# A change to a kernel

A Trainium2 kernel in raw Bass for eight cores. Each change is traced through the code before it is run; then its result is given, and at the end why.

## The inputs

From the reference program:

~~~python
kernel_name = 'mk_adj_resnorm_d1_adj_256_c655f7'
_drawn_inputs = setup_inputs
def setup_inputs(seed: int = 0):
    np.random.seed(seed)
    _w = jnp.asarray
    def _rec_inputs():
        import jax
        import jax.numpy as jnp
        _gk = jax.random.key(seed)
        x = -0.0005207 + 1.001 * jax.random.normal(jax.random.fold_in(_gk, 1), (8, 2048, 256), jnp.float32)
        _a = jax.random.bernoulli(jax.random.fold_in(_gk, 2), 0.015625, (8, 2048, 2048))
        _a = jnp.logical_or(_a, jnp.swapaxes(_a, -1, -2))
        _a = jnp.logical_or(_a, jnp.eye(2048, dtype=bool))
        adj = _a.astype(jnp.int32)
        return x, adj
    x, adj = _rec_inputs()
    def _L0_gnn_setup():
        import jax, jax.numpy as jnp
        import numpy as np
        NEG_INF = -1000000000.0
        LRELU_ALPHA = 0.2
        key = jax.random.key(seed)
        k1, k2, k3, k4, k5 = jax.random.split(key, 5)
        B, N, Din, H, F = (8, 1024, 256, 4, 64)
        X = jax.random.normal(k1, (B, N, Din), dtype=jnp.float32)
        A = jax.random.randint(k2, (B, N, N), 0, 2).astype(jnp.int32)
        W = jax.random.normal(k3, (Din, H * F), dtype=jnp.float32) * np.sqrt(2.0 / (Din + H * F))
        a_src = jax.random.normal(k4, (H, F), dtype=jnp.float32) * np.sqrt(2.0 / (1 + F))
        a_dst = jax.random.normal(k5, (H, F), dtype=jnp.float32) * np.sqrt(2.0 / (1 + F))
        return {'X': X, 'A': A, 'W': W, 'a_src': a_src, 'a_dst': a_dst}
    _L0_gnn_all = _L0_gnn_setup()
    _L0_gnn_in = {k: v for k, v in _L0_gnn_all.items() if k in ('W', 'a_src', 'a_dst', )}
    del _L0_gnn_all
    return {
        "x": x,
        "adj": adj,
        "L0_gnn_W": _L0_gnn_in["W"],
        "L0_gnn_a_src": _L0_gnn_in["a_src"],
        "L0_gnn_a_dst": _L0_gnn_in["a_dst"],
    }
def setup_inputs(seed=0):
    import zlib
    import numpy as np
    out = dict(_drawn_inputs(seed))
    spreads = {}
    factors = {}
    for name, (base, spread) in spreads.items():
        noise = np.random.default_rng([zlib.crc32(name.encode()), seed]).standard_normal(out[name].shape)
        drawn = base * np.exp(spread * noise) if base else spread * noise
        out[name] = jnp.asarray(drawn.astype(out[name].dtype))
    for name, factor in factors.items():
        out[name] = (out[name] * factor).astype(out[name].dtype)
    return out
~~~

## The kernel

This version passes the check below. Parts that the changes do not touch are left out, as marked.

~~~python
import numpy as np
import concourse.bass as bass
from concourse import mybir
from contextlib import ExitStack
F32, F16 = mybir.dt.float32, mybir.dt.float16
# ... lines 6 to 12 stand in the diff
    P = 128
    DC = D // P
    NJ = N // P
    HALF = N // 2
    NI = HALF // P
    NU = 2 * H
    CJ = 4
    NCH = NJ // CJ
    M = NU * NCH
    C = F + 1
    V = 2 * C
    NBANKS = 8
    SLOTS = 4
    UNIT_BANKS = 2 * NI // SLOTS
    FIRST_AUX = 6
# ... lines 28 to 33 stand in the diff
    SBR = 3
    SLOPE = 0.2
    ONE = 8
    ONES = ONE * 0x01010101
    BIG = float(2.0 ** 100)
# ... lines 39 to 42 left out
    H1 = 2
    P1 = SD + H1 * F
# ... lines 45 to 51 stand in the diff
    x_tiles = x.rearrange("(t p) d -> p t d", p=P)
    out_tiles = out.rearrange("(t p) d -> p t d", p=P)
    adj_tiles = adjT.rearrange("(t p) i -> t p i", p=P)
    ctx = ExitStack()
    with ctx:
        def sb(name, shape, dt):
            return ctx.enter_context(nc.sbuf_tensor(name, shape, dt))
        def pb(name, shape, dt):
            return ctx.enter_context(nc.psum_tensor(name, shape, dt))
        def sem(name):
            return ctx.enter_context(nc.semaphore(name))
        adj_in = sb("adj_in", [P, ARING, HALF], I32)
        adj_code = sb("adj_code", [P, 2, NJ, HALF], U8)
        sign = sb("sign", [P, SRING, CJ, HALF], U8)
        pos = sb("pos", [P, RING, CJ, HALF], U8)
        neg = sb("neg", [P, RING, CJ, HALF], U8)
        s_bc = sb("s_bc", [P, SBR, HALF], F32)
        xT_sb = sb("xT_sb", [P, DC, N], F32)
        w_aug = sb("w_aug", [P, DC, SD + D], F32)
        wh = sb("wh", [P, H, NJ, C], F32)
# ... lines 72 to 78 stand in the diff
        top_row = sb("top_row", [H, 1], F32)
        top_diag = sb("top_diag", [H, H], F32)
        squares = sb("squares", [P, H + NX], F32)
        x_square = sb("x_square", [P, 1], F32)
        w_square = sb("w_square", [P, H], F32)
        w_top = sb("w_top", [P, H], F32)
        w_inv = sb("w_inv", [P, H], F32)
# ... lines 86 to 88 left out
        edge_n = sb("edge_n", [P, 2, H, NJ], F32)
        lift = sb("lift", [P, H, NJ], F32)
        x_mean = sb("x_mean", [P, 2, DC], F32)
        fold = sb("fold", [P, H, C], F32)
        ones = sb("ones", [P, P], F32)
# ... lines 94 to 97 left out
        id32 = sb("id32", [P, P], F32)
# ... lines 99 to 102 left out
        expo = sb("expo", [P, 2, NI, F], F32)
# ... lines 104 to 107 left out
        half_power = sb("half_power", [P, H], F32)
        rstd = sb("rstd", [P, NJ], F32)
# ... lines 110 to 116 stand in the diff
        x_sum = expo[:, :, :, :].rearrange("p a t f -> p (a t f)").rearrange("p (c n) -> p c n", c=DC)
        res = xT_sb[:, :, :].rearrange("p c n -> p (c n)").rearrange("p (t d) -> p t d", d=D)
# ... lines 119 to 128 stand in the diff
            return UNIT_BANKS * (u % 2) + 2 * g + it // SLOTS
        def slot_of(u, it, g):
            first = it % SLOTS * C
            return banks[:, bank_of(u, it, g), first:first + C]
        def bank_sums(u, lo, hi, g):
            return banks[:, bank_of(u, lo, g), 0:(hi - lo) * C].rearrange("p (t c) -> p t c", c=C)
        def unit_sums(u, g):
            first = bank_of(u, 0, g)
# ... lines 137 to 148 stand in the diff
        res_loaded = [sem(f"res_loaded{i}") for i in range(2)]
        out_stored = sem("out_stored")
        consts_made = sem("consts_made")
# ... lines 152 to 158 stand in the diff
        sd_kept = sem("sd_kept")
        wh1_kept = sem("wh1_kept")
# ... lines 161 to 164 left out
        xsum_steps = sem("xsum_steps")
        tops_made = sem("tops_made")
# ... lines 167 to 169 left out
        factor_steps = sem("factor_steps")
        squares_made = sem("squares_made")
        squares_shared = sem("squares_shared")
        square_steps = sem("square_steps")
        w_top_made = sem("w_top_made")
        w_inv_steps = sem("w_inv_steps")
        xmean_steps = sem("xmean_steps")
        exps_made = sem("exps_made")
        mean_made = sem("mean_made")
        fold_made = sem("fold_made")
# ... lines 180 to 189 stand in the diff
        pos_made = sem("pos_made")
        neg_made = sem("neg_made")
# ... lines 192 to 201 left out
        out_by_scalar = sem("out_by_scalar")
        shift_made = sem("shift_made")
# ... lines 204 to 238 stand in the diff
            def load_adj(n):
                if n >= ARING:
                    sp.wait_ge(adj_coded, n - ARING + 1)
                half, t = n // NJ, n % NJ
                sp.dma_start(adj_in[:, n % ARING, :], adj_tiles[t, :, half * HALF:(half + 1) * HALF]
                             ).then_inc(adj_loaded[n % ARING], 16)
            def load_s(u):
                half, h = of_unit(u)
                if u >= SBR:
                    sp.wait_ge(scalar_signs, NCH * (u - SBR + 1))
                    sp.wait_ge(vector_signs, vsigns(NCH * (u - SBR + 1) - 1))
                sp.dma_start(s_bc[:, u % SBR, :],
                             s_rows[h:h + 1, half * HALF:(half + 1) * HALF].to_broadcast([P, HALF])
                             ).then_inc(s_loaded[u % SBR], 16)
            def load_res(half):
                sp.dma_start(res[:, half * NI:(half + 1) * NI, :], x_tiles[:, half * NI:(half + 1) * NI, :]
# ... lines 255 to 278 stand in the diff
            load_res(0)
            for n in range(NJ, NJ + ARING):
                load_adj(n)
# ... lines 282 to 291 left out
            for t in range(0, NI, 2):
                sp.wait_ge(out_made, t + 2)
                sp.dma_start(out_tiles[:, t:t + 2, :], res[:, t:t + 2, :]).then_inc(out_stored, 16)
            for g, (lo, hi) in enumerate(END):
                sp.wait_ge(out_by_scalar, min(hi, END_SCALAR))
                if hi > END_SCALAR:
                    sp.wait_ge(out_made, NI + hi - END_SCALAR)
                sp.dma_start(out_tiles[:, NI + lo:NI + hi, :], res[:, NI + lo:NI + hi, :]).then_inc(out_stored, 16)
# ... lines 300 to 333 stand in the diff
            pool.memset(one_row[:, :], 1.0).then_inc(consts_made, 1)
            pool.memset(zeros[:, :], 0.0).then_inc(consts_made, 1)
# ... lines 336 to 357 stand in the diff
        @block.scalar
        def _(act):
            def keep_proj1(b):
                n = min(PB, NJ - PB * b)
                src = acc[:, b, 0:n * P1].rearrange("p (t c) -> p t c", c=P1)
                act.wait_ge(proj1_made, b + 1)
                act.activation(sd[:, :, PB * b:PB * b + n], src[:, :, 0:SD].rearrange("p t c -> p c t"), ACT.Copy
                               ).then_inc(sd_kept, 1)
                act.activation(wh[:, 0:H1, PB * b:PB * b + n, 0:F],
                               src[:, :, SD:P1].rearrange("p t (h f) -> p h t f", f=F), ACT.Copy).then_inc(wh1_kept, 1)
            def keep_sbc(i):
                act.wait_ge(sbc_made, i + 1)
                act.activation(s_bc[:, 0, i * 512:(i + 1) * 512], s_spread[:, i, :], ACT.Copy).then_inc(sbc_kept, 1)
            def keep_proj2(r):
                act.wait_ge(proj2_made, r + 1)
                act.activation(wh[:, H1:H, 2 * r:2 * r + 2, 0:F],
                               aux[:, (r + 1) % 2, 0:2 * P2].rearrange("p (t h f) -> p h t f", t=2, f=F), ACT.Copy
                               ).then_inc(wh_kept, 1)
            def signs(m, lo=0, hi=CJ):
                u, c = m // NCH, m % NCH
# ... lines 378 to 384 stand in the diff
                    act.wait_ge(pos_made, m - SRING + 1)
                    act.wait_ge(neg_made, m - SRING + 1)
                for i in range(lo, min(hi, ON_SCALAR[m])):
                    a = act.activation(sign[:, m % SRING, i, :].bitcast(F8), s_bc[:, u % SBR, :], ACT.Relu,
# ... lines 389 to 405 stand in the diff
            def square(i, src, scale):
                n = src.shape[-1]
                if i:
                    act.wait_ge(squares_made, i)
# ... lines 410 to 454 stand in the diff
                signs(m)
                if u < H - 1 and c >= 2:
# ... lines 457 to 459 left out
                if m == NCH:
# ... lines 461 to 463 left out
            def end_exp(g):
                lo, hi = END[g]
                act.wait_ge(heads_made, U + 1 + g)
                act.activation(expo[:, U % 2, lo:hi, :], head[:, U % 2, lo:hi, :], ACT.Exp).then_inc(elu_exp, 1)
# ... lines 468 to 477 left out
        def _(dve):
            def code(n):
                half, t = n // NJ, n % NJ
                dve.wait_ge(adj_loaded[n % ARING], 16 * (n // ARING + 1))
                dve.tensor_scalar(adj_code[:, half, t, :], adj_in[:, n % ARING, :], 0.0, float(ONE),
                                   ALU.is_gt, ALU.mult).then_inc(adj_coded, 1)
            def signs(m):
                u, c = m // NCH, m % NCH
                h = u % H
                if ON_SCALAR[m] == CJ:
                    return
                if m == 0:
                    dve.wait_ge(sbc_kept, 2)
                elif u:
                    dve.wait_ge(s_loaded[u % SBR], 16 * (u // SBR + (u % SBR != 0)))
                if m >= SRING:
                    dve.wait_ge(pos_made, m - SRING + 1)
                    dve.wait_ge(neg_made, m - SRING + 1)
                for i in range(ON_SCALAR[m], CJ):
                    dve.tensor_scalar(sign[:, m % SRING, i, :], s_bc[:, u % SBR, :],
                                      neg_d[:, h, CJ * c + i:CJ * c + i + 1], float(ONE), ALU.is_gt, ALU.mult
                                      ).then_inc(vector_signs, 1)
            def pos_mask(m):
                half, c = m // NCH // H, m % NCH
                dve.wait_ge(adj_coded, NJ * half + CJ * (c + 1))
                dve.wait_ge(scalar_signs, m + 1)
                if vsigns(m):
                    dve.wait_ge(vector_signs, vsigns(m))
                if m >= RING:
                    dve.wait_ge(sums_added, NI * (m - RING + 1))
                dve.tensor_tensor(words(pos[:, m % RING, :, :]), words(sign[:, m % SRING, :, :]),
                                  words(adj_code[:, half, CJ * c:CJ * (c + 1), :]), ALU.bitwise_and
                                  ).then_inc(pos_made, 1)
            def neg_mask(m):
                half, c = m // NCH // H, m % NCH
# ... lines 513 to 540 stand in the diff
                dve.wait_ge(sums_added, NI * NCH * (u + 1))
                if u == 0:
                    dve.wait_ge(fold_added, 1)
                    dve.wait_ge(exps_made, 3)
                dve.tensor_tensor(by_bank(row[:, u % 2, :, :]), unit_sums(u, 0),
                                  by_bank(lift[:, h, half * NI:(half + 1) * NI].unsqueeze(2).to_broadcast([P, NI, C])),
                                  ALU.mult).then_inc(sums_lifted, 1)
            def join_sums(u):
                dve.wait_ge(sums_lifted, u + 1)
                dve.tensor_tensor(by_bank(row[:, u % 2, :, :]), by_bank(row[:, u % 2, :, :]), unit_sums(u, 1),
                                  ALU.add).then_inc(rows_made, 1)
            def make_recip(u):
                dve.wait_ge(rows_made, u + 1)
                dve.reciprocal(recip[:, u % 2, :], row[:, u % 2, :, F]).then_inc(recip_steps, 1)
# ... lines 555 to 564 left out
            def res_of(u):
                half, h = of_unit(u)
                return res[:, half * NI:(half + 1) * NI, h * F:(h + 1) * F]
            def add_exp(u):
                dve.wait_ge(res_loaded[u // H], 16)
                dve.wait_ge(elu_exp, u + 1)
                dve.scalar_tensor_tensor(res_of(u), expo[:, u % 2, :, :], 1.0, res_of(u), ALU.min, ALU.add
                                         ).then_inc(elu_steps, 1)
            def add_head(u):
# ... lines 574 to 606 stand in the diff
            dve.tensor_tensor(shifted[:, :, :], d, D_bc, ALU.subtract).then_inc(factor_steps, 1)
            dve.tensor_tensor(above[:, 0, :, :], s, D_bc, ALU.add).then_inc(factor_steps, 1)
            dve.wait_ge(w_top_made, 1)
# ... lines 610 to 651 stand in the diff
            signs(NCH)
            dve.wait_ge(mean_made, 1)
            dve.tensor_tensor(fold[:, :, 0:F], aux[:, 1, 0:D].rearrange("p (h f) -> p h f", f=F),
                              w_inv[:, :].unsqueeze(2).to_broadcast([P, H, F]), ALU.mult).then_inc(fold_made, 1)
            dve.wait_ge(fold_made, 2)
            for i in range(3):
# ... lines 658 to 660 left out
                dve.tensor_scalar(fold_part[:, i, :, :], rest, 1.0, None, ALU.mult).then_inc(fold_split, 1)
# ... lines 662 to 666 left out
            def norm_stats(t, part=None):
                cols = slice(0, D) if part is None else (slice(0, EARLY), slice(EARLY, D))[part]
                dve.bn_stats(stats[:, t % NI, part or 0, :], res[:, t, cols]).then_inc(norm_steps, 1)
# ... lines 670 to 674 left out
            def norm_out(t):
                dve.tensor_scalar(res[:, t, :], res[:, t, :], moments[:, t, 0:1], rstd[:, t:t + 1],
                                  ALU.subtract, ALU.mult).then_inc(out_made, 1)
# ... lines 678 to 680 left out
            for m in range(NCH, M):
# ... lines 682 to 719 left out
                if m in (NCH * (H + 2), NCH * (H + 2) + 1):
                    part = m - NCH * (H + 2)
# ... lines 722 to 726 left out
            def end_lift(g):
                lo, hi = END[g]
                dve.wait_ge(sums_added, NI * (M - 1) + hi)
                dve.tensor_tensor(row[:, U % 2, lo:hi, :], bank_sums(U, lo, hi, 0),
                                  lift[:, H - 1, NI + lo:NI + hi].unsqueeze(2).to_broadcast([P, hi - lo, C]),
                                  ALU.mult).then_inc(sums_lifted, 1)
            def end_join(g):
                lo, hi = END[g]
                dve.wait_ge(sums_lifted, U + g + 1)
                dve.tensor_tensor(row[:, U % 2, lo:hi, :], row[:, U % 2, lo:hi, :], bank_sums(U, lo, hi, 1),
                                  ALU.add).then_inc(rows_made, 1)
            def end_recip(g):
                rows = slice(*END[g])
                dve.wait_ge(rows_made, U + g + 1)
                dve.reciprocal(recip[:, U % 2, rows], row[:, U % 2, rows, F]).then_inc(recip_steps, 1)
# ... lines 742 to 746 left out
            def end_head(g):
                rows = slice(*END[g])
                dve.wait_ge(recip_steps, 2 * U + 2 * g + 2)
                dve.tensor_tensor(head[:, U % 2, rows, :], row[:, U % 2, rows, 0:F],
                                  recip_w[:, U % 2, rows].unsqueeze(2).to_broadcast([P, END[g][1] - END[g][0], F]),
                                  ALU.mult).then_inc(heads_made, 1)
            def end_rows(g):
                return res[:, NI + END[g][0]:NI + END[g][1], (H - 1) * F:D]
            def end_add_exp(g):
                dve.wait_ge(elu_exp, U + g + 1)
                dve.scalar_tensor_tensor(end_rows(g), expo[:, U % 2, slice(*END[g]), :], 1.0, end_rows(g),
                                         ALU.min, ALU.add).then_inc(elu_steps, 1)
            def end_add_head(g):
                dve.wait_ge(elu_steps, 2 * U + 2 * g + 1)
                dve.scalar_tensor_tensor(end_rows(g), head[:, U % 2, slice(*END[g]), :], 0.0, end_rows(g),
                                         ALU.max, ALU.add).then_inc(elu_steps, 1)
# ... lines 763 to 779 left out
            def end_shift(g):
                lo, hi = END[g]
                dve.wait_ge(rstd_made, 2 + g)
                dve.scalar_tensor_tensor(shift[:, lo:hi], moments[:, NI + lo:NI + hi, 0], -1.0, rstd[:, NI + lo:NI + hi],
                                         ALU.mult, ALU.mult).then_inc(shift_made, 1)
# ... lines 785 to 816 left out
        def _(pe):
            def project1(t):
                for c in range(DC):
                    m = pe.matmul(p1_of(t), xT_sb[:, c, t * P:(t + 1) * P], w_aug[:, c, 0:P1],
                                  start=(c == 0), stop=(c == DC - 1))
# ... lines 822 to 831 stand in the diff
                    pe.wait_ge(wh_kept, r - 1)
                for k in range(2):
                    t = 2 * r + k
                    for c in range(DC):
                        m = pe.matmul(aux[:, (r + 1) % 2, k * P2:(k + 1) * P2], xT_sb[:, c, t * P:(t + 1) * P],
                                      w_aug[:, c, P1:SD + D], start=(c == 0), stop=(c == DC - 1))
                m.then_inc(proj2_made, 1)
            def open_chunk(m):
# ... lines 840 to 849 stand in the diff
            def add_fold(u, part, start):
                for i in range(3):
                    m = pe.matmul(bank_sums(u, part * SLOTS, (part + 1) * SLOTS, 1), one_row[0:1, :],
                                  fold_part[0:1, i, u % H, :].unsqueeze(1).to_broadcast([1, SLOTS, C]),
# ... lines 854 to 864 left out
            def add_sums(m, it):
                u, c = m // NCH, m % NCH
                for g, mask in enumerate((pos, neg)):
                    for k in range(CJ):
                        j = CJ * c + k
                        for lo in (0, C):
                            i = pe.matmul(slot_of(u, it, g), mask[:, m % RING, k, it * P:(it + 1) * P].bitcast(F8),
                                          val_rows[:, u % H, g, j, lo:lo + C], start=False, stop=False,
                                          skip_group_check=True)
                i.then_inc(sums_added, 1)
            def chunk(m):
                u, c = m // NCH, m % NCH
                if c == 0:
                    open_unit(u)
# ... lines 879 to 896 stand in the diff
            pe.transpose(top_turned, top[:, :], id32[:, :]).then_inc(tops_turned, 1)
            pe.wait_ge(sd_kept, NB1)
            pe.wait_ge(square_steps, 2)
            pe.transpose(sT_turned, sd[:, 0:H, :].rearrange("p h t -> p (h t)"), id32[:, :]).then_inc(sT_made, 1)
# ... lines 901 to 917 stand in the diff
            for c in range(DC):
                i = pe.matmul(aux[:, 1, 0:D], x_mean[:, 1, c:c + 1].to_broadcast([P, P]), w_aug[:, c, SD:SD + D],
                              start=(c == 0), stop=(c == DC - 1))
            i.then_inc(mean_made, 1)
            chunk(3)
# ... lines 923 to 929 left out
    args = [nc.dram_tensor("xT", (d, n), F32, kind="ExternalInput").ap(),
            nc.dram_tensor("x", (n, d), F32, kind="ExternalInput").ap(),
            nc.dram_tensor("adjT", (n, n), I32, kind="ExternalInput").ap(),
            nc.dram_tensor("w", (d, h * f), F32, kind="ExternalInput").ap(),
            nc.dram_tensor("a_src", (h, f), F32, kind="ExternalInput").ap(),
            nc.dram_tensor("a_dst", (h, f), F32, kind="ExternalInput").ap(),
# ... lines 936 to 951 left out
~~~

## The check

Each version is built for the chip and then run in the instruction-level simulator with its race detector on. The run must end, and the outputs must be finite and agree with the reference within bounds. A version can fail by a data race, a semaphore race, a deadlock, NaN or inf, wrong values, a read of memory that it has not written, or a refusal by the build. The simulator fills memory that was never written with NaN and refuses most reads of bytes that still belong to an earlier tile.

## Change 1, to the kernel above

~~~diff
--- before.py
+++ after.py
@@ -6,7 +6,7 @@
 F8, I32, U8, BF16 = mybir.dt.float8e4, mybir.dt.int32, mybir.dt.uint8, mybir.dt.bfloat16
 ALU, ACT, AX = mybir.AluOpType, mybir.ActivationFunctionType, mybir.AxisListType
 NCORES = 8
-ON_SCALAR = ((1, 4, 4, 3) + (4, 4, 4, 4) + (4, 4, 4, 3) + (4, 3, 4, 3) + (4, 3, 4, 3) * 4)
+ON_SCALAR = ((2, 3, 4, 4) + (4, 4, 4, 4) + (4, 4, 4, 3) + (4, 3, 4, 3) + (4, 3, 4, 3) * 4)
 def gat_resnorm(nc, xT, x, adjT, w, a_src, a_dst, out):
     D, N = xT.shape
     H, F = a_src.shape
@@ -28,6 +28,8 @@
     SD = 2 * H
     XB = 512
     NX = N // XB
+    XLOADS = 2
+    XL = N // XLOADS
     RING = 5
     SRING = 3
     ARING = 6
@@ -45,7 +47,7 @@
     P2 = (H - H1) * F
     PB = 512 // P1
     NB1 = -(-NJ // PB)
-    WARM = 11
+    WARM = (6, 8)
     NR2 = NJ // 2
     XSMALL = 2.0 ** -12
     s_rows = nc.dram_tensor("s_rows", (H, N), F32).ap()
@@ -72,7 +74,7 @@
         sd = sb("sd", [P, SD, NJ], F32)
         sT = sb("sT", [H * NJ, P], F32)
         val_rows = sb("val_rows", [P, H, 2, NJ, V], F16)
-        scaled = sb("scaled", [P, 4, NJ // 2, C], F32)
+        scaled = sb("scaled", [P, 2, NJ, C], F32)
         neg_d = sb("neg_d", [P, H, NJ], F32)
         big_d = sb("big_d", [P, H, NJ], F32)
         top = sb("top", [P, H], F32)
@@ -110,7 +112,7 @@
         shift = sb("shift", [P, NI], F32)
         pre_n = neg[:, RING - 1, :, :].rearrange("p k n -> p (k n)").bitcast(F32)
         pre_p = pos[:, RING - 1, :, :].rearrange("p k n -> p (k n)").bitcast(F32)
-        a_bc = pre_n[:, 0:2 * D].rearrange("p (i d) -> p i d", i=2)
+        a_row = pre_n[0:1, 0:2 * D]
         a_prod = pre_p[:, 0:DC * 2 * D].rearrange("p (c i d) -> p c i d", c=DC, i=2)
         warm = sign[:, SRING - 1, 0, :].bitcast(F16)
         squared = head[:, :, :, :].rearrange("p a t f -> p (a t f)").rearrange("p (c n) -> p c n", c=DC)
@@ -119,10 +121,11 @@
         banks = pb("banks", [P, NBANKS, 512], F32)
         acc = banks[:, 0:FIRST_AUX, :]
         aux = banks[:, FIRST_AUX:NBANKS, :]
+        a_spread = aux[:, 1, 0:2 * D].rearrange("p (i d) -> p i d", i=2)
+        s_spread = aux[:, 0:HALF // 512, :]
         last1 = (NJ - PB * (NB1 - 1)) * P1
         top_turned = acc[0:H, NB1 - 1, last1:last1 + P]
         D_spread = acc[:, NB1 - 1, last1 + P:last1 + P + H]
-        s_spread = acc[:, 0:HALF // 512, :]
         squares_spread = aux[:, 0, 0:H + NX]
         sT_turned = aux[0:H * NJ, 0, 0:P]
         def bank_of(u, it, g):
@@ -137,12 +140,12 @@
             return banks[:, first:first + 2, 0:SLOTS * C].rearrange("p b (t c) -> p b t c", c=C)
         def by_bank(t):
             return t.rearrange("p (b t) c -> p b t c", t=SLOTS)
-        def tiles_of(part):
-            return slice(part * NJ // 2, (part + 1) * NJ // 2)
         def p1_of(t):
             return acc[:, t // PB, (t % PB) * P1:(t % PB + 1) * P1]
         w_loaded = sem("w_loaded")
-        xT_loaded = [sem(f"xT_loaded{i}") for i in range(NX)]
+        a_loaded = sem("a_loaded")
+        a_shared = sem("a_shared")
+        xT_loaded = [sem(f"xT_loaded{i}") for i in range(XLOADS)]
         adj_loaded = [sem(f"adj_loaded{i}") for i in range(ARING)]
         s_stored = sem("s_stored")
         s_loaded = [sem(f"s_loaded{i}") for i in range(SBR)]
@@ -152,7 +155,6 @@
         ident_made = sem("ident_made")
         warm_made = sem("warm_made")
         waug_steps = sem("waug_steps")
-        waug_by_pool = sem("waug_by_pool")
         proj1_made = sem("proj1_made")
         sbc_made = sem("sbc_made")
         sbc_kept = sem("sbc_kept")
@@ -180,10 +182,8 @@
         d_flipped = sem("d_flipped")
         big_made = sem("big_made")
         scaled_by_vector = sem("scaled_by_vector")
-        scaled_by_pool = sem("scaled_by_pool")
         highs_by_scalar = sem("highs_by_scalar")
         lows_by_vector = sem("lows_by_vector")
-        lows_by_pool = sem("lows_by_pool")
         adj_coded = sem("adj_coded")
         scalar_signs = sem("scalar_signs")
         vector_signs = sem("vector_signs")
@@ -204,35 +204,20 @@
         var_made = sem("var_made")
         rstd_made = sem("rstd_made")
         out_made = sem("out_made")
-        VPIECES = 4
-        VECTOR_PIECES = 1
-        SCALAR_HIGHS = VPIECES
         END = [(t, t + SLOTS) for t in range(0, NI, SLOTS)]
         END_SCALAR = NI - 3
         NFACTOR = 5
-        XWIDTHS = [XB >> (i + 1) for i in range(3)]
-        NXSUM = NX - 1 + len(XWIDTHS)
+        FIRST = ((0, CJ), (CJ, NJ))
         def vsigns(m):
             return sum(CJ - ON_SCALAR[i] for i in range(m + 1))
-        def wait_values(eng, h, part):
-            eng.wait_ge(lows_by_vector, VECTOR_PIECES + 2 * h)
-            if h == 0:
-                eng.wait_ge(lows_by_pool, 2 * (part + 1) - VECTOR_PIECES)
-        def place_of(n):
-            return n % 2 + (2 if n >= VECTOR_PIECES else 0)
-        def head_values(h, g):
-            return val_rows[:, h, g, :, :]
-        def head_scaled(g):
-            return scaled[:, 2 * g:2 * g + 2, :, :].rearrange("p a t c -> p (a t) c")
-        def piece(n):
-            return n // VPIECES, n % VPIECES // 2, n % 2
+        def values_by(h, g):
+            return 2 * h + g + 3
+        def wait_values(eng, h, c):
+            eng.wait_ge(lows_by_vector, values_by(h, 1) if h or c else 2)
         def of_unit(u):
             return u // H, u % H
         def words(t):
             return t.rearrange("p k n -> p (k n)").bitcast(I32)
-        def weigh(eng, c):
-            return eng.tensor_tensor(a_prod[:, c, :, :], a_bc[:, :, :],
-                                     w_aug[:, c, SD:SD + D].unsqueeze(1).to_broadcast([P, 2, D]), ALU.mult)
         block = ctx.enter_context(nc.Block())
         @block.sync
         def _(sp):
@@ -255,24 +240,22 @@
                              ).then_inc(res_loaded[half], 16)
             sp.dma_start(w_aug[:, :, SD:SD + D], w.rearrange("(c p) d -> p c d", p=P)).then_inc(w_loaded, 16)
             for i, a in enumerate((a_src, a_dst)):
-                sp.dma_start(a_bc[:, i, :], a.rearrange("(o h) f -> o (h f)", o=1).to_broadcast([P, D])
-                             ).then_inc(w_loaded, 16)
-            for b in range(NX):
-                sp.dma_start(xT_sb[:, :, b * XB:(b + 1) * XB],
-                             xT[:, b * XB:(b + 1) * XB].rearrange("(c p) n -> p c n", p=P)
+                sp.dma_start(a_row[:, i * D:(i + 1) * D], a.rearrange("(o h) f -> o (h f)", o=1)).then_inc(a_loaded, 16)
+            for b in range(XLOADS):
+                sp.dma_start(xT_sb[:, :, b * XL:(b + 1) * XL],
+                             xT[:, b * XL:(b + 1) * XL].rearrange("(c p) n -> p c n", p=P)
                              ).then_inc(xT_loaded[b], 16)
-                if b == 1:
-                    load_adj(0)
-            for n in range(1, 7):
+            for n in range(8):
                 load_adj(n)
             sp.wait_ge(sT_kept, 1)
             sp.dma_start(s_rows.rearrange("h (t p) -> (h t) p", p=P), sT[:, :]).then_inc(s_stored, 16)
-            load_adj(7)
+            load_adj(8)
+            load_adj(9)
             sp.wait_ge(s_stored, 16)
             load_s(1)
+            for n in range(10, NJ):
+                load_adj(n)
             load_s(2)
-            for n in range(8, NJ):
-                load_adj(n)
             sp.wait_ge(proj2_made, NR2)
             sp.wait_ge(xsum_steps, NX - 1)
             sp.wait_ge(squares_made, H + NX)
@@ -300,34 +283,12 @@
             sp.wait_ge(out_stored, 16 * (NI // 2 + len(END)))
         @block.gpsimd
         def _(pool):
-            def factors_of(n):
-                h, part, g = piece(n)
-                return (wh[:, h, tiles_of(part), :],
-                        edge_n[:, g, h, tiles_of(part)].unsqueeze(2).to_broadcast([P, NJ // 2, C]))
-            def scale_values(n):
-                if n == VECTOR_PIECES:
-                    pool.wait_ge(factor_steps, NFACTOR)
-                    pool.wait_ge(w_inv_steps, 2)
-                if n - VECTOR_PIECES >= 2:
-                    pool.wait_ge(lows_by_pool, n - VECTOR_PIECES - 1)
-                pool.tensor_tensor(scaled[:, place_of(n), :, :], *factors_of(n), ALU.mult).then_inc(scaled_by_pool, 1)
-            def low_values(n):
-                h, part, g = piece(n)
-                pool.wait_ge(highs_by_scalar, n + 1)
-                pool.tensor_tensor(val_rows[:, h, g, tiles_of(part), C:V], scaled[:, place_of(n), :, :],
-                                   val_rows[:, h, g, tiles_of(part), 0:C], ALU.subtract).then_inc(lows_by_pool, 1)
-            def make_values(lo, hi):
-                scale_values(lo)
-                for n in range(lo, hi):
-                    if n + 1 < hi:
-                        scale_values(n + 1)
-                    low_values(n)
             def norm_rstd(i, t, n):
                 pool.wait_ge(var_made, i + 1)
                 pool.tensor_tensor(rstd[:, t:t + n], var_eps[:, t:t + n], minus_half[:, 0:n], ALU.pow
                                    ).then_inc(rstd_made, 1)
+            pool.memset(ones[:, :], 1.0).then_inc(consts_made, 1)
             pool.memset(id32[:, :], 0.0).then_inc(consts_made, 1)
-            pool.memset(ones[:, :], 1.0).then_inc(consts_made, 1)
             pool.memset(fold[:, :, F:C], TINY).then_inc(fold_made, 1)
             pool.memset(minus_half[:, :], -0.5).then_inc(consts_made, 1)
             pool.memset(half_power[:, :], 0.5).then_inc(consts_made, 1)
@@ -336,22 +297,16 @@
             pool.wait_ge(consts_made, 6)
             pool.affine_select(out=id32[:, :], in_=id32[:, :], compare_op=ALU.not_equal, fill=1.0, base=0,
                                pattern=[[-1, P]], channel_multiplier=1).then_inc(ident_made, 1)
-            pool.wait_ge(w_loaded, 16 * 3)
-            weigh(pool, DC - 1).then_inc(waug_by_pool, 1)
             pool.wait_ge(xT_loaded[0], 16)
             for b in range(1, NX):
-                pool.wait_ge(xT_loaded[b], 16)
+                if b * XB == XL:
+                    pool.wait_ge(xT_loaded[1], 16)
                 if b >= 2:
                     pool.wait_ge(xsum_steps, b - 1)
                 pool.tensor_tensor(x_sum[:, :, :], xT_sb[:, :, 0:XB] if b == 1 else x_sum[:, :, :],
                                    xT_sb[:, :, b * XB:(b + 1) * XB], ALU.add).then_inc(xsum_steps, 1)
             pool.wait_ge(square_steps, 2)
             pool.tensor_tensor(w_top[:, :], w_square[:, :], half_power[:, :], ALU.pow).then_inc(w_top_made, 1)
-            make_values(VECTOR_PIECES, VPIECES)
-            for i, n in enumerate(XWIDTHS):
-                pool.wait_ge(xsum_steps, NX - 1 + i)
-                pool.tensor_tensor(x_sum[:, :, 0:n], x_sum[:, :, 0:n], x_sum[:, :, n:2 * n], ALU.add
-                                   ).then_inc(xsum_steps, 1)
             norm_rstd(0, 0, NI)
             for g, (lo, hi) in enumerate(END):
                 norm_rstd(1 + g, NI + lo, hi - lo)
@@ -378,7 +333,7 @@
                 h = u % H
                 if u == 0 and lo == 0:
                     act.wait_ge(sbc_kept, 2)
-                    act.wait_ge(big_made, 1)
+                    act.wait_ge(big_made, 1 if m == 0 else 2)
                 elif c == 0:
                     act.wait_ge(s_loaded[u % SBR], 16 * (u // SBR + (u % SBR != 0)))
                 if m >= SRING:
@@ -389,17 +344,13 @@
                                        bias=big_d[:, h, CJ * c + i:CJ * c + i + 1], scale=BIG, saturate=False)
                 if hi >= ON_SCALAR[m]:
                     a.then_inc(scalar_signs, 1)
-            def high_values(n):
-                h, part, g = piece(n)
-                if n < VECTOR_PIECES:
-                    act.wait_ge(scaled_by_vector, n + 1)
-                else:
-                    act.wait_ge(scaled_by_pool, n - VECTOR_PIECES + 1)
-                act.activation(val_rows[:, h, g, tiles_of(part), 0:C], scaled[:, place_of(n), :, :], ACT.Copy
-                               ).then_inc(highs_by_scalar, 1)
+            def first_highs(i, g):
+                act.wait_ge(scaled_by_vector, 2 * i + g + 1)
+                t = slice(*FIRST[i])
+                act.activation(val_rows[:, 0, g, t, 0:C], scaled[:, g, t, :], ACT.Copy).then_inc(highs_by_scalar, 1)
             def head_highs(h, g):
-                act.wait_ge(scaled_by_vector, VECTOR_PIECES + 2 * (h - 1) + g + 1)
-                act.activation(head_values(h, g)[:, :, 0:C], head_scaled(g), ACT.Copy).then_inc(highs_by_scalar, 1)
+                act.wait_ge(scaled_by_vector, values_by(h, g))
+                act.activation(val_rows[:, h, g, :, 0:C], scaled[:, g, :, :], ACT.Copy).then_inc(highs_by_scalar, 1)
             def head_exp(u):
                 act.wait_ge(heads_made, u + 1)
                 act.activation(expo[:, u % 2, :, :], head[:, u % 2, :, :], ACT.Exp).then_inc(elu_exp, 1)
@@ -410,45 +361,50 @@
                 act.activation(squared[:, :, 0:n], src, ACT.Square, scale=scale, accum_out=squares[:, i:i + 1]
                                ).then_inc(squares_made, 1)
             def square_x(b):
-                act.wait_ge(xT_loaded[b], 16)
+                act.wait_ge(xT_loaded[b * XB // XL], 16)
                 square(H + b, xT_sb[:, :, b * XB:(b + 1) * XB], XSMALL)
-            act.wait_ge(w_loaded, 16 * 3)
+            def keep_big(i, lo, hi):
+                act.wait_ge(sd_kept, -(-hi // PB))
+                act.activation(big_d[:, :, lo:hi], sd[:, H:SD, lo:hi], ACT.Copy, scale=BIG).then_inc(big_made, 1)
+            act.wait_ge(w_loaded, 16)
             for h in range(H):
                 square(h, w_aug[:, :, SD + h * F:SD + (h + 1) * F], 1 / XSMALL)
-            for b in range(NX - 1):
-                square_x(b)
+            square_x(0)
+            square_x(1)
             keep_proj1(0)
             keep_proj1(1)
-            square_x(NX - 1)
+            keep_big(0, 0, 2 * PB)
+            square_x(2)
+            square_x(3)
+            keep_sbc(0)
+            keep_sbc(1)
+            signs(0)
             for b in range(2, NB1):
                 keep_proj1(b)
+            keep_big(1, 2 * PB, NJ)
             act.wait_ge(sT_made, 1)
             act.activation(sT[:, :], sT_turned, ACT.Copy).then_inc(sT_kept, 1)
-            act.wait_ge(sd_kept, NB1)
-            act.activation(big_d[:, :, :], sd[:, H:SD, :], ACT.Copy, scale=BIG).then_inc(big_made, 1)
-            keep_proj2(0)
+            signs(1, 0, 1)
             act.wait_ge(factor_steps, 1)
             act.activation(edge[:, 0, :, :], shifted[:, :, :], ACT.Exp).then_inc(exps_made, 1)
             act.activation(edge[:, 1, :, :], shifted[:, :, :], ACT.Exp, scale=SLOPE).then_inc(exps_made, 1)
-            keep_sbc(0)
-            keep_sbc(1)
-            signs(0)
-            high_values(0)
+            keep_proj2(0)
+            signs(1, 1, 2)
+            first_highs(0, 0)
+            first_highs(0, 1)
             keep_proj2(1)
-            high_values(1)
+            signs(1, 2, CJ)
             keep_proj2(2)
-            signs(1)
+            first_highs(1, 0)
+            first_highs(1, 1)
+            signs(2)
             keep_proj2(3)
-            high_values(2)
-            high_values(3)
             keep_proj2(4)
-            signs(2)
-            keep_proj2(5)
-            signs(3)
-            keep_proj2(6)
-            keep_proj2(7)
             act.wait_ge(factor_steps, 3)
             act.activation(lift[:, :, :], above[:, 1, :, :], ACT.Exp, scale=1 - SLOPE).then_inc(exps_made, 1)
+            signs(3)
+            for r in range(5, NR2):
+                keep_proj2(r)
             head_highs(1, 0)
             for m in range(NCH, M):
                 u, c = m // NCH, m % NCH
@@ -513,28 +469,26 @@
                 dve.scalar_tensor_tensor(words(neg[:, m % RING, :, :]), words(sign[:, m % SRING, :, :]), ONES,
                                          words(adj_code[:, half, CJ * c:CJ * (c + 1), :]),
                                          ALU.bitwise_xor, ALU.bitwise_and).then_inc(neg_made, 1)
-            def scale_values():
-                h, part, g = piece(0)
-                dve.tensor_tensor(scaled[:, place_of(0), :, :], wh[:, h, tiles_of(part), :],
-                                  edge_n[:, g, h, tiles_of(part)].unsqueeze(2).to_broadcast([P, NJ // 2, C]),
+            def first_scale(i, g):
+                t = slice(*FIRST[i])
+                dve.tensor_tensor(scaled[:, g, t, :], wh[:, 0, t, :],
+                                  edge_n[:, g, 0, t].unsqueeze(2).to_broadcast([P, FIRST[i][1] - FIRST[i][0], C]),
                                   ALU.mult).then_inc(scaled_by_vector, 1)
-            def low_values():
-                h, part, g = piece(0)
-                dve.wait_ge(highs_by_scalar, 1)
-                dve.tensor_tensor(val_rows[:, h, g, tiles_of(part), C:V], scaled[:, place_of(0), :, :],
-                                  val_rows[:, h, g, tiles_of(part), 0:C], ALU.subtract).then_inc(lows_by_vector, 1)
+            def first_lows(i, g):
+                t = slice(*FIRST[i])
+                dve.wait_ge(highs_by_scalar, 2 * i + g + 1)
+                dve.tensor_tensor(val_rows[:, 0, g, t, C:V], scaled[:, g, t, :], val_rows[:, 0, g, t, 0:C],
+                                  ALU.subtract).then_inc(lows_by_vector, 1)
             def head_scale(h, g):
-                if h == 1 and g == 1:
-                    dve.wait_ge(lows_by_pool, SCALAR_HIGHS - VECTOR_PIECES)
                 if h == H1 and g == 0:
                     dve.wait_ge(wh_kept, NR2)
-                dve.wait_ge(lows_by_vector, VECTOR_PIECES + (2 * (h - 2) + g + 1 if h > 1 else 0))
-                dve.tensor_tensor(head_scaled(g), wh[:, h, :, :],
+                dve.wait_ge(lows_by_vector, values_by(h - 1, g))
+                dve.tensor_tensor(scaled[:, g, :, :], wh[:, h, :, :],
                                   edge_n[:, g, h, :].unsqueeze(2).to_broadcast([P, NJ, C]), ALU.mult
                                   ).then_inc(scaled_by_vector, 1)
             def head_lows(h, g):
-                dve.wait_ge(highs_by_scalar, SCALAR_HIGHS + 2 * (h - 1) + g + 1)
-                dve.tensor_tensor(head_values(h, g)[:, :, C:V], head_scaled(g), head_values(h, g)[:, :, 0:C],
+                dve.wait_ge(highs_by_scalar, values_by(h, g))
+                dve.tensor_tensor(val_rows[:, h, g, :, C:V], scaled[:, g, :, :], val_rows[:, h, g, :, 0:C],
                                   ALU.subtract).then_inc(lows_by_vector, 1)
             def lift_sums(u):
                 half, h = of_unit(u)
@@ -574,33 +528,44 @@
                 dve.wait_ge(elu_steps, 2 * u + 1)
                 dve.scalar_tensor_tensor(res_of(u), head[:, u % 2, :, :], 0.0, res_of(u), ALU.max, ALU.add
                                          ).then_inc(elu_steps, 1)
+            def flip_d(lo, hi):
+                dve.wait_ge(sd_kept, -(-hi // PB))
+                dve.tensor_scalar(neg_d[:, :, lo:hi], sd[:, H:SD, lo:hi], -1.0, None, ALU.mult).then_inc(d_flipped, 1)
             dve.memset(warm, 0.0).then_inc(warm_made, 1)
-            dve.wait_ge(w_loaded, 16 * 3)
-            for c in range(DC - 1):
-                weigh(dve, c).then_inc(waug_steps, 1)
+            dve.wait_ge(w_loaded, 16)
+            dve.wait_ge(a_shared, 1)
             for c in range(DC):
-                if c < DC - 1:
-                    dve.wait_ge(waug_steps, c + 1)
-                else:
-                    dve.wait_ge(waug_by_pool, 1)
+                dve.tensor_tensor(a_prod[:, c, :, :], w_aug[:, c, SD:SD + D].unsqueeze(1).to_broadcast([P, 2, D]),
+                                  a_spread, ALU.mult).then_inc(waug_steps, 1)
+            for c in range(DC):
+                dve.wait_ge(waug_steps, c + 1)
                 dve.tensor_reduce(w_aug[:, c, 0:SD], a_prod[:, c, :, :].rearrange("p i (h f) -> p (i h) f", f=F),
                                   AX.X, ALU.add).then_inc(waug_steps, 1)
-            for n in range(3):
-                code(n)
+            flip_d(0, 2 * PB)
+            code(0)
+            code(1)
+            dve.wait_ge(d_flipped, 1)
+            signs(0)
+            code(2)
+            code(3)
+            pos_mask(0)
+            neg_mask(0)
+            code(4)
             dve.wait_ge(sd_kept, NB1)
             dve.tensor_reduce(top[:, :], sd[:, H:SD, :], AX.X, ALU.max).then_inc(tops_made, 1)
-            dve.tensor_scalar(neg_d[:, :, :], sd[:, H:SD, :], -1.0, None, ALU.mult).then_inc(d_flipped, 1)
+            flip_d(2 * PB, NJ)
             dve.wait_ge(squares_shared, 1)
             dve.tensor_reduce(x_square[:, :], squares_spread[:, H:H + NX], AX.X, ALU.add).then_inc(square_steps, 1)
             dve.wait_ge(square_steps, 1)
             dve.tensor_scalar(w_square[:, :], squares_spread[:, 0:H], x_square[:, 0:1], FLOOR, ALU.mult, ALU.max
                               ).then_inc(square_steps, 1)
+            code(5)
             dve.wait_ge(tops_turned, 1)
             dve.tensor_reduce(top_row[:, :], top_turned, AX.X, ALU.max).then_inc(diag_steps, 1)
             dve.wait_ge(diag_steps, 1)
             dve.wait_ge(ident_made, 1)
             dve.tensor_scalar(top_diag[:, :], id32[0:H, 0:H], top_row[:, 0:1], None, ALU.mult).then_inc(diag_steps, 1)
-            code(3)
+            code(6)
             s, d = sd[:, 0:H, :], sd[:, H:SD, :]
             D_bc = D_spread.unsqueeze(2).to_broadcast([P, H, NJ])
             dve.wait_ge(tops_shared, 1)
@@ -610,42 +575,43 @@
             dve.reciprocal(w_inv[:, :], w_top[:, :]).then_inc(w_inv_steps, 1)
             dve.tensor_scalar(wh[:, :, :, F], w_top[:, :].unsqueeze(2).to_broadcast([P, H, NJ]), 1.0, None, ALU.mult
                               ).then_inc(w_inv_steps, 1)
+            dve.wait_ge(d_flipped, 2)
+            signs(1)
             dve.wait_ge(factor_steps, 2)
             dve.tensor_scalar(above[:, 1, :, :], above[:, 0, :, :], 0.0, REACH, ALU.max, ALU.min).then_inc(factor_steps, 1)
-            dve.wait_ge(exps_made, 2)
             dve.wait_ge(w_inv_steps, 2)
             for g in range(2):
+                dve.wait_ge(exps_made, g + 1)
                 dve.scalar_tensor_tensor(edge_n[:, g, :, :], edge[:, g, :, :], VSCALE,
                                          w_inv[:, :].unsqueeze(2).to_broadcast([P, H, NJ]), ALU.mult, ALU.mult
                                          ).then_inc(factor_steps, 1)
-            dve.wait_ge(factor_steps, NFACTOR)
-            scale_values()
-            dve.wait_ge(d_flipped, 1)
-            signs(0)
-            pos_mask(0)
-            low_values()
-            neg_mask(0)
-            signs(1)
-            for n in range(4, 8):
+            dve.wait_ge(wh1_kept, NB1)
+            for g in range(2):
+                dve.wait_ge(factor_steps, NFACTOR - 1 + g)
+                first_scale(0, g)
+            code(7)
+            first_lows(0, 0)
+            first_lows(0, 1)
+            first_scale(1, 0)
+            pos_mask(1)
+            first_scale(1, 1)
+            neg_mask(1)
+            first_lows(1, 0)
+            code(8)
+            first_lows(1, 1)
+            for n in range(9, 12):
                 code(n)
-            pos_mask(1)
-            neg_mask(1)
-            for n in range(8, 11):
-                code(n)
-            signs(2)
-            code(11)
             pos_mask(2)
             head_scale(1, 0)
             neg_mask(2)
             head_scale(1, 1)
             for n in range(12, 15):
                 code(n)
-            dve.wait_ge(xsum_steps, NXSUM)
-            dve.tensor_reduce(x_mean[:, 0, :], x_sum[:, :, 0:XWIDTHS[-1]], AX.X, ALU.add).then_inc(xmean_steps, 1)
-            signs(3)
+            dve.wait_ge(xsum_steps, NX - 1)
+            dve.tensor_reduce(x_mean[:, 0, :], x_sum[:, :, :], AX.X, ALU.add).then_inc(xmean_steps, 1)
+            code(NJ - 1)
             dve.wait_ge(xmean_steps, 1)
             dve.tensor_scalar(x_mean[:, 1, :], x_mean[:, 0, :], TINY / N, None, ALU.mult).then_inc(xmean_steps, 1)
-            code(NJ - 1)
             pos_mask(3)
             neg_mask(3)
             head_lows(1, 0)
@@ -822,10 +788,9 @@
                 if t % PB == PB - 1 or t == NJ - 1:
                     m.then_inc(proj1_made, 1)
             def spread_s(i):
-                for k in range(512 // P):
-                    t = i * 512 // P + k
-                    m = pe.matmul(s_spread[:, i, k * P:(k + 1) * P], id32[0:NJ, t:t + 1].to_broadcast([NJ, P]),
-                                  sT[0:NJ, :], start=True, stop=True)
+                for c in range(DC):
+                    m = pe.matmul(s_spread[:, i, :], w_aug[:, c, 0:1].to_broadcast([P, P]),
+                                  xT_sb[:, c, i * 512:(i + 1) * 512], start=(c == 0), stop=(c == DC - 1))
                 m.then_inc(sbc_made, 1)
             def project2(r):
                 if r >= 2:
@@ -840,10 +805,8 @@
                 u, c = m // NCH, m % NCH
                 pe.wait_ge(pos_made, m + 1)
                 pe.wait_ge(neg_made, m + 1)
-                if c == 0:
-                    wait_values(pe, u % H, 0)
-                if c == NCH // 2:
-                    wait_values(pe, u % H, 1)
+                if c < 2:
+                    wait_values(pe, u % H, c)
             def clear(u, b):
                 pe.matmul(banks[:, UNIT_BANKS * (u % 2) + b, 0:SLOTS * C], zeros[:, 0:P], zeros[:, :],
                           start=True, stop=False, skip_group_check=True)
@@ -879,18 +842,29 @@
                 open_chunk(m)
                 for it in range(NI):
                     add_sums(m, it)
+            def warm_up(n):
+                for i in range(n):
+                    pe.matmul(aux[:, 0, :], warm[:, 0:P], warm, start=True, stop=True)
             pe.wait_ge(warm_made, 1)
-            for i in range(WARM):
-                pe.matmul(aux[:, 0, :], warm[:, 0:P], warm, start=True, stop=True)
-            pe.wait_ge(waug_steps, 2 * DC - 1)
-            for t in range(NJ):
-                if t % (XB // P) == 0:
-                    pe.wait_ge(xT_loaded[t * P // XB], 16)
+            warm_up(WARM[0])
+            pe.wait_ge(consts_made, 1)
+            pe.wait_ge(a_loaded, 32)
+            pe.matmul(aux[:, 1, 0:2 * D], ones[0:1, :], a_row, start=True, stop=True).then_inc(a_shared, 1)
+            warm_up(WARM[1])
+            pe.wait_ge(waug_steps, 2 * DC)
+            pe.wait_ge(xT_loaded[0], 16)
+            for t in range(NJ // 2):
                 project1(t)
+            for i in range(HALF // 512):
+                spread_s(i)
+            pe.wait_ge(xT_loaded[1], 16)
+            for t in range(NJ // 2, NJ):
+                project1(t)
+            pe.wait_ge(sbc_kept, HALF // 512)
             pe.wait_ge(squares_made, H + NX)
-            pe.wait_ge(consts_made, 6)
             pe.matmul(squares_spread, ones[:, :], squares[:, :], start=True, stop=True).then_inc(squares_shared, 1)
             project2(0)
+            pe.wait_ge(consts_made, 6)
             pe.wait_ge(ident_made, 1)
             pe.wait_ge(tops_made, 1)
             pe.wait_ge(wh1_kept, NB1)
@@ -901,17 +875,16 @@
             pe.wait_ge(diag_steps, 2)
             pe.matmul(D_spread, ones[0:H, :], top_diag[:, :], start=True, stop=True).then_inc(tops_shared, 1)
             pe.wait_ge(sT_kept, 1)
-            for i in range(HALF // 512):
-                spread_s(i)
-            for r in range(1, 5):
-                project2(r)
+            project2(1)
+            project2(2)
             pe.wait_ge(factor_steps, 2)
-            pe.wait_ge(sbc_kept, HALF // 512)
             chunk(0)
+            project2(3)
+            project2(4)
+            chunk(1)
             project2(5)
-            chunk(1)
-            for r in range(6, NR2):
-                project2(r)
+            project2(6)
+            project2(7)
             chunk(2)
             pe.wait_ge(wh_kept, NR2)
             pe.wait_ge(xmean_steps, 2)
~~~

### Trace

1. The diff, in order.
- `ON_SCALAR` begins (2, 3, 4, 4). `XLOADS`=2, `XL`=1024, `WARM`=(6, 8).
- `scaled` becomes [P, 2, NJ, C]. `a_bc` becomes `a_row` on one partition. `a_spread` is in bank 7, `s_spread` moves from banks 0–1 to 6–7.
- Semaphores: `a_loaded` and `a_shared` are new, `xT_loaded` has two entries, three pool semaphores go.
- The value pieces become `FIRST` = (0,4), (4,16), counted by `values_by`.
- Sync: two x loads, adjacency loads reordered around the s store.
- Pool: the value work, the weighting and the x folding go; `ones` is set first.
- Scalar: `keep_big` in two parts, signs and highs reordered.
- Vector: weighting from PSUM, `flip_d` in two parts, new interleaving.
- Tensor: a broadcast matmul, `spread_s` from x, reordered projections and chunks.

2. Constants: NJ=16, CJ=4, NCH=4, DC=2, P1=136, PB=3, NB1=6, RING=5, SRING=3, ARING=6. `scaled` keeps its bytes (4·8 = 2·16 tiles). `ON_SCALAR` has 4+4+4+4+16=32 entries, equal to M. No space sum is needed.

3. Who writes `a_spread` before it is read? Two DMAs fill `a_row`, each adding 16 to `a_loaded`; the PE waits for 32, so both have landed. It also waits `consts_made` 1. The Pool's first increment is now `ones`, and the six increments come from one engine's in-order stream. The matmul has K=1, 512 fp32 columns, exactly bank 7. The vector engine waits `a_shared` 1. Its product has one PSUM input, which the Trainium skill allows (its PSUM page forbids only a second tensor input from PSUM). The `a_prod` view is 1024 floats, the whole 4096-byte slot. The reduces wait `waug_steps` 1 and 2. Closed.

4. Can PSUM banks 6 and 7 collide? `warm_up` writes bank 6 only, while the vector engine reads bank 7. `spread_s(1)` writes bank 7 after `pe.wait_ge(waug_steps, 2 * DC)` = 4, past both products. `squares_spread` (bank 6) and `project2(0)` (bank 7) follow `sbc_kept` 2. `sT_turned` reuses bank 6 after `square_steps` 2, when the vector reads are over. `project2(1)` takes bank 6 after `sT_kept`; `project2(2)` takes bank 7 after `wh_kept` 1. Each reuse has its wait.

5. Is the new `spread_s` the right quantity? The stationary operand repeats `w_aug[:, c, 0:1]`, the src column of head 0, over 128 columns; the moving operand is 512 columns of x. Two c passes accumulate, so every partition gets s of head 0. i=0, 1 cover columns 0–1023, all within `xT_loaded[0]`, already awaited. Unit 0 is half 0, head 0, as needed. A rounding difference from `sd` only matters near the kink, where both branches agree. The values hold.

6. x loads: `square_x(b)` indexes b·512//1024 = 0,0,1,1. Project tiles 0–7 need load 0; 8–15 follow the wait on load 1. Pool: b=1 reads columns 0–1023, b=2 meets 1024==XL and waits load 1, b=2 and 3 also wait `xsum_steps` 1 and 2. Three increments match `NX - 1`. The reduce over all 512 columns waits 3, and `res` overwrites x only after that count and `proj2_made` 8. `spread_s` precedes those projections on the in-order PE.

7. Are early columns of `neg_d` and `big_d` ready? `keep_big(0, 0, 6)` and `flip_d(0, 6)` wait `sd_kept` 2, that is tiles 0–5. Chunk 0 uses columns 0–1 on scalar (`big_made` 1) and 2–3 on vector (`d_flipped` 1). Chunk 1 uses 4–6 after `big_made` 2 and 7 after `d_flipped` 2. Split calls of `signs(1, ...)` write i=0, 1, 2; only the last has hi=4≥3 and increments. `vsigns` is 2, 3, 3, 3, which matches the emitted vector signs. `signs(3)` reuses slot 0 after `pos_made` and `neg_made` 1. The warm data in slot 2 is overwritten by `signs(2)`, ordered behind `sbc_made` from the later PE matmul.

8. Values. Scales, highs and lows all run (0,0), (0,1), (1,0), (1,1): counts 1–4. `first_scale` waits `factor_steps` 4 then 5, having waited `w_inv_steps` 2 and `wh1_kept` 6, so all 65 columns exist. The edge factors wait `exps_made` 1 and 2 respectively. `chunk(0)` reads j=0–3 and waits lows 2; `chunk(1)` waits `values_by(0,1)`=4. Head 1 gives 5 and 6; head 3 gives 9 and 10. `head_scale(1,0)` overwrites `scaled[:, 0]` after lows 3, `head_scale(1,1)` after lows 4. `head_highs(1,0)` waits scale 5, `head_lows(1,0)` highs 5. The counts agree, so removing the pool waits loses no ordering.

9. Does the early reorder deadlock? The PE does tiles 0–7 and `spread_s`, letting scalar pass `keep_proj1(1)`, then `keep_sbc`. Scalar finishes all squares before `keep_sbc`, so PE's `squares_made` 8 is met. Vector `signs(0)` needs `sbc_kept` 2; then `pos_mask(0)` needs codes 0–3 and scalar sign 1. `tops_made` follows code 4. SP loads 0–7 before blocking on `sT_kept`: load 6 needs one code, load 7 two. Codes 0 to 4 need no later load, so `sT_kept` is reached. Loads 8 and 9 need 3 and 4 codes.

10. The middle: scalar passes factor step 1, `keep_proj2(0)`, and first highs after scales 1 and 2. `keep_proj2(1)` and `(2)` use projections issued before `chunk(0)`. `pos_mask(1)` waits scalar signs 2, sent before highs (1,0), and needs codes 0–7, all issued. `chunk(0)` needs lows 2, already before that mask. `keep_proj2(3)`, `(4)` follow `chunk(0)`; `chunk(1)` needs lows 4, whose highs precede `signs(2)`. Projections 5–7 follow `chunk(1)` and wait `wh_kept` 4–6, which scalar supplies. Vector reaches `neg_mask(3)` before `head_lows(1,0)`, whose highs wait for projection 7. Load 15 needs 10 codes, present before code 15. No cycle.

11. Accumulators: `chunk(0)` uses banks 0–3 after `wh1_kept` 6 and `factor_steps` 2; bank 5's `D_spread` is outside it. Dropping the later `sbc_kept` wait is harmless, since `s_spread` left banks 0–1 and the wait moved earlier. `load_s(3)` reuses slot 0 after scalar signs 4 and vector signs 3. Unit opening and later fold lines are left out.

12. The riskiest new access is the reuse of banks 6–7 by `s_spread`, closed by `waug_steps` 4 before and `pe.wait_ge(sbc_kept, HALF // 512)` after. No printed line leads to a failure; the forecast is a pass.

Verdict before the run: it passes the check (chance of passing: 86 in 100).

### Result

The version passed the check. It also gave the right result on a Trainium2 chip.

## Why change 1 passed

A near version failed with a data race:

~~~text
PsumBankConflict: PSUM bank conflict (core 0): PE WRITE(banks) and the earlier DVE READ(banks) both use PSUM bank 5, partitions 0-31, and nothing orders them: the earlier instruction is DVE instruction #12 and engine PE is only synchronized with DVE instructions through #5.
Prior Instruction I-512 : DVE TensorReduce wait:S[squares_shared]>=1 out=[dt.float32@x_square_set:[[1, 128], [1, 1]]] in=[dt.float32@banks_set+2960:[[4096, 128], [1, 4]]] op=AluOpType.add axis=AxisListType.X  update:S[square_steps]++1
[cut]
~~~

From that version to this one (the hunks that bear on the fault; 3 others are left out):

~~~diff
--- before.py
+++ after.py
@@ -125,9 +125,8 @@
         s_spread = aux[:, 0:HALF // 512, :]
         last1 = (NJ - PB * (NB1 - 1)) * P1
-        after1 = acc[:, NB1 - 1, last1:512]
-        top_turned = after1[0:H, 0:P]
-        sT_turned = after1[0:H * NJ, P:2 * P]
-        D_spread = after1[:, 2 * P:2 * P + H]
-        squares_spread = after1[:, 2 * P + H:2 * P + 2 * H + NX]
+        top_turned = acc[0:H, NB1 - 1, last1:last1 + P]
+        D_spread = acc[:, NB1 - 1, last1 + P:last1 + P + H]
+        squares_spread = aux[:, 0, 0:H + NX]
+        sT_turned = aux[0:H * NJ, 0, 0:P]
         def bank_of(u, it, g):
             return UNIT_BANKS * (u % 2) + 2 * g + it // SLOTS
@@ -859,10 +858,10 @@
             for i in range(HALF // 512):
                 spread_s(i)
-            pe.wait_ge(squares_made, H + NX)
-            pe.matmul(squares_spread, ones[:, :], squares[:, :], start=True, stop=True).then_inc(squares_shared, 1)
             pe.wait_ge(xT_loaded[1], 16)
             for t in range(NJ // 2, NJ):
                 project1(t)
             pe.wait_ge(sbc_kept, HALF // 512)
+            pe.wait_ge(squares_made, H + NX)
+            pe.matmul(squares_spread, ones[:, :], squares[:, :], start=True, stop=True).then_inc(squares_shared, 1)
             project2(0)
             pe.wait_ge(consts_made, 6)
@@ -872,11 +871,12 @@
             pe.transpose(top_turned, top[:, :], id32[:, :]).then_inc(tops_turned, 1)
             pe.wait_ge(sd_kept, NB1)
+            pe.wait_ge(square_steps, 2)
             pe.transpose(sT_turned, sd[:, 0:H, :].rearrange("p h t -> p (h t)"), id32[:, :]).then_inc(sT_made, 1)
             pe.wait_ge(diag_steps, 2)
             pe.matmul(D_spread, ones[0:H, :], top_diag[:, :], start=True, stop=True).then_inc(tops_shared, 1)
+            pe.wait_ge(sT_kept, 1)
             project2(1)
             project2(2)
             pe.wait_ge(factor_steps, 2)
-            pe.wait_ge(sT_kept, 1)
             chunk(0)
             project2(3)
~~~

The easiest place to break was the short-lived PSUM results packed beside the projections. The deciding rule comes from the message and the Trainium skill's PSUM page: two engines may not use one bank and quadrant unordered, even at different columns.

In the near version `squares_spread` lay in `acc[:, NB1 - 1, ...]`, bank 5. Offset 2960 is 5·512 + 400, and 400 is last1 136 + 256 + H 4 + H 4. Its matmul preceded `for t in range(NJ // 2, NJ)`, and tile 15 projects into bank 15 // 3 = 5. The PE had last synchronized with DVE at `waug_steps` 4, which is instruction #5. Instruction #12 is the `x_square` reduce. The conflicting write is likely `project1(15)`, since the next PE write to bank 5 waits for `tops_made`.

Here `squares_spread = aux[:, 0, 0:H + NX]` is bank 6, and its matmul follows all `project1` calls and `pe.wait_ge(sbc_kept, HALF // 512)`. `project2(0)` uses bank 7. The next bank-6 write, `sT_turned`, stands behind `pe.wait_ge(square_steps, 2)`, after both DVE reads. `project2(1)` then waits for `sT_kept` 1. The near version on a chip: not run.

The trace in hindsight. The forecast was right. Step 4 decided it: it placed `squares_spread` in bank 6 and closed the next write there with `square_steps` 2. Step 12 put the main risk on `s_spread`; the near version broke on `squares_spread`, which step 4 had covered. The result settles step 5's argument that computing s directly from x is accurate enough for the check. Step 11 left unit opening and later fold lines aside as not printed, and the pass covers them for this run.

To carry over. When projections are split and small matmul results share PSUM with them, list per bank every later PE write and the wait that orders it behind each other engine's last read, even where the columns are disjoint.
